# A change to a kernel

A Trainium2 kernel in raw Bass. Each change is traced through the code before it is run; then its result is given, and at the end why.

## The inputs

The reference program's inputs, by name, type and shape:

~~~text
dense_ctx: float32 [512, 16]
ids: int32 [512, 48]
tbl_0: float32 [1000, 32]
tbl_1: float32 [12500, 32]
tbl_2: float32 [1000, 32]
tbl_3: float32 [125000, 32]
tbl_4: float32 [1000, 32]
tbl_5: float32 [125000, 32]
tbl_6: float32 [1000, 32]
tbl_7: float32 [12500, 32]
tbl_8: float32 [12500, 32]
tbl_9: float32 [1000, 32]
tbl_10: float32 [1000, 32]
tbl_11: float32 [1000, 32]
tbl_12: float32 [125000, 32]
tbl_13: float32 [125000, 32]
tbl_14: float32 [1000, 32]
tbl_15: float32 [1250, 32]
tbl_16: float32 [125000, 32]
tbl_17: float32 [12500, 32]
tbl_18: float32 [1250, 32]
tbl_19: float32 [125000, 32]
tbl_20: float32 [1000, 32]
tbl_21: float32 [1000, 32]
tbl_22: float32 [1250, 32]
tbl_23: float32 [125000, 32]
tbl_24: float32 [12500, 32]
tbl_25: float32 [1000, 32]
tbl_26: float32 [12500, 32]
tbl_27: float32 [12500, 32]
tbl_28: float32 [1000, 32]
tbl_29: float32 [1000, 32]
tbl_30: float32 [1000, 32]
tbl_31: float32 [1000, 32]
tbl_32: float32 [1250, 32]
tbl_33: float32 [1000, 32]
tbl_34: float32 [1000, 32]
tbl_35: float32 [1000, 32]
tbl_36: float32 [1250, 32]
tbl_37: float32 [1000, 32]
tbl_38: float32 [1250, 32]
tbl_39: float32 [1000, 32]
tbl_40: float32 [1250, 32]
tbl_41: float32 [1250, 32]
tbl_42: float32 [1000, 32]
tbl_43: float32 [1000, 32]
tbl_44: float32 [1000, 32]
tbl_45: float32 [1000, 32]
tbl_46: float32 [1000, 32]
tbl_47: float32 [1000, 32]
W_top1: float32 [448, 512]
b_top1: float32 [512]
W_top2: float32 [512, 256]
b_top2: float32 [256]
W_top3: float32 [256, 1]
L0_rec_W1: float32 [2304, 128]
L0_rec_b1: float32 [128]
L0_rec_W2: float32 [6144, 128]
L0_rec_b2: float32 [128]
L0_rec_W3: float32 [6144, 128]
L0_rec_b3: float32 [128]
~~~

## The kernel

This version passes the check below. Parts that the changes do not touch are left out, as marked.

~~~python
from contextlib import ExitStack
import numpy as np
import concourse.bass as bass
import concourse.mybir as mybir
ROWS = [1000, 12500, 1000, 125000, 1000, 125000, 1000, 12500, 12500, 1000, 1000, 1000, 125000, 125000,
        1000, 1250, 125000, 12500, 1250, 125000, 1000, 1000, 1250, 125000, 12500, 1000, 12500, 12500,
        1000, 1000, 1000, 1000, 1250, 1000, 1000, 1000, 1250, 1000, 1250, 1000, 1250, 1250, 1000, 1000,
        1000, 1000, 1000, 1000]
F = len(ROWS)
E = 32
B = 512
P = 128
NB = B // P
TILES = NB * E
CTX = 16
SHIFTS = F // 2 + 1
PAIRS = F * (F + 1) // 2
KT = -(-PAIRS // P)
REST = PAIRS - (KT - 1) * P
COPIES = (0, 32, 64)
STACK = COPIES[-1] + REST
assert REST <= 32
Z = KT * P
Q = 4
BANKS = F // Q
RING = 5
HID1, HID2 = 512, 256
TAKES = ("ADADADADADAD", "DADADADADADD")
A_BANKS = [[n for n in range(BANKS) if t[n] == "A"] for t in TAKES]
D_BANKS = [[n for n in range(BANKS) if t[n] == "D"] for t in TAKES]
NA = [len(a) for a in A_BANKS]
PRODS, FMAS = [Q * len(a) for a in A_BANKS], [Q * len(d) for d in D_BANKS]
CHAINS = 2
SUMS = [n for n in NA]
ADDED = 2
CHUNKS = (1, 0, 2, 3)
PIECES = 4
SPREAD, GROUP, EARLY = 8, 12, 8
W1_SETUP = 8
KF = KT - 1
L1_PASSES = 3 * KF + 1
SETUP = W1_SETUP + 2 * BANKS
PAIR_BANK = (1, 0, 1)
PAIRS_AT = (12, 14, 17)
SCALE = 4
HALF_RANGE = 2.0 ** -13
SQUARE = 2.0 ** -8
TINY = 1e-30
TINY0 = 1e-15
EXPONENT = 0x7F800000
def build(nc, ids, tables, ctx_in, select, pairs_of, w_pair, w_pair_t, w2, w3, b_cin, wt1, bt1, wt2, bt2, wt3, out):
    f32, f16, i32, u32 = mybir.dt.float32, mybir.dt.float16, mybir.dt.int32, mybir.dt.uint32
    ALU, ACT, AX = mybir.AluOpType, mybir.ActivationFunctionType, mybir.AxisListType
    with ExitStack() as stack:
        def sb(name, shape, dt=f32):
            return stack.enter_context(nc.sbuf_tensor(name, shape, dt))
        def ps(name, shape, dt=f32):
            return stack.enter_context(nc.psum_tensor(name, shape, dt))
        def sem(name):
            return stack.enter_context(nc.semaphore(name))
        def wait(eng, s, value):
            if not (isinstance(value, int) and value <= 0):
                eng.wait_ge(s, value)
        ids_sb = sb("ids_sb", [P, NB, F], i32)
        emb = sb("emb", [P, NB, F, E])
        xx = sb("xx", [P, TILES, F])
        n0, n1 = NA[0] * Q * P, NA[1] * Q * P
        work = sb("work", [P, n0 + n1 + Z])
# ... lines 69 to 71 left out
        w1s = sb("w1s", [P, KT, P])
        w1b = sb("w1b", [P, KT, P])
        wsq = sb("wsq", [P, KT, P])
        w1h, w1l = sb("w1h", [P, KT, P], f16), sb("w1l", [P, KF, P], f16)
        zh, zl = sb("zh", [P, KF, P], f16), sb("zl", [P, KF, P], f16)
        wst, zst = w1h[:, KF, :], sb("zst", [P, P], f16)
        sel = sb("sel", [2 * F, Z], f16)
        member = sb("member", [P, KT, F])
        xs0 = sb("xs0", [P, 2, F])
        x0hl = sb("x0hl", [P, 2, P], f16)
        x0T = sb("x0T", [P, P], f16)
        mx0, sc0 = sb("mx0", [P, 2, 2]), sb("sc0", [P, 2])
        mp0, mpsq, msq = sb("mp0", [P, 2]), sb("mpsq", [P, 2]), sb("msq", [P, 2])
        whi = [sb(f"whi{l}", [P, F * P], f16) for l in (2, 3)]
        wlo = [sb(f"wlo{l}", [P, F * P], f16) for l in (2, 3)]
        bcin = sb("bcin", [P, 3, P])
        brow = sb("brow", [1, 3 * P])
        ones = sb("ones", [1, P])
        eye32 = sb("eye32", [P, P])
        eye16 = sb("eye16", [P, P], f16)
        wmax = sb("wmax", [P, 16])
        wmaxr = sb("wmaxr", [1, 6])
        wpow, winv = sb("wpow", [P, 2]), sb("winv", [P, 2])
        zunit = sb("zunit", [P, 1])
        xc = [sb(f"xc{l}", [P, 2, F]) for l in (2, 3)]
        hi = [sb(f"hi{l}", [P, P], f16) for l in (1, 2)]
        lo = [sb(f"lo{l}", [P, P], f16) for l in (1, 2)]
        xT = [sb(f"xT{l}", [P, 2, 2, P], f16) for l in (1, 2)]
        acc = [sb(f"acc{l}", [P, CHAINS * P]) for l in (2, 3)]
        part = [sb(f"part{l}", [P, Q * P]) for l in (2, 3)]
        rest = [sb(f"rest{l}", [P, 2 * P]) for l in (2, 3)]
        psum = [sb(f"psum{l}", [P, P]) for l in (2, 3)]
        msum = [sb(f"msum{l}", [P, P]) for l in (2, 3)]
        tot = [sb(f"tot{l}", [P, 2]) for l in (1, 2)]
        mp = [sb(f"mp{l}", [P, 1]) for l in (1, 2)]
        mpw = [sb(f"mpw{l}", [P, 1]) for l in (1, 2)]
        sc = [sb(f"sc{l}", [P, 1]) for l in (1, 2)]
        pooled = sb("pooled", [P, NB + 1, 3, P])
        low = sb("low", [P, NB, F + CTX])
        hT = sb("hT", [P, 4, B])
        wt1_sb = sb("wt1_sb", [P, 4, HID1])
        wt2_sb = sb("wt2_sb", [P, HID1 // P, HID2])
        wt3_sb = sb("wt3_sb", [P, HID2 // P])
        bt1_sb = sb("bt1_sb", [P, HID1 // P])
        bt2_sb = sb("bt2_sb", [P, HID2 // P])
        y_sb = sb("y_sb", [1, B])
        flat = xx[:].rearrange("p t w -> p (t w)")
        h1 = flat[:, 0:4 * B].rearrange("p (c n) -> p c n", n=B)
        h2 = flat[:, 4 * B:6 * B].rearrange("p (c n) -> p c n", n=B)
# ... lines 121 to 123 left out
        ends = ps("ends", [P, Q * P])
# ... lines 125 to 132 left out
        s_first = [sem(f"gathered0_{g}") for g in range(F // GROUP)]
        s_gather = [None] + [sem(f"gathered{b}") for b in range(1, NB)]
        s_const = sem("constants_ready")
        s_wchain, s_wpe, s_split = sem("weight_scale_steps"), sem("weight_scale_pe"), sem("weights_hi")
        s_setup = sem("setup_done")
        s_scaled = sem("weights_scaled_in_psum")
        s_xx = sem("xx_tiles")
        s_x0 = sem("x0_scale_steps")
        s_xs0, s_x0hi, s_x0lo = sem("x0_scaled"), sem("x0_hi"), sem("x0_lo")
        s_msq = sem("layer1_unit")
# ... lines 143 to 147 left out
        s_last = sem("last_sums")
        s_mpsq = sem("x0_unit_squared")
        s_l1 = sem("layer1_in_psum")
        s_m = [sem(f"merged{l}") for l in (2, 3)]
        s_pre = [sem(f"pre{l}") for l in (1, 2, 3)]
        s_relu = [sem(f"relu{l}") for l in (1, 2)]
        s_scale = [sem(f"scale{l}_steps") for l in (1, 2)]
        s_hi = [sem(f"hi{l}_ready") for l in (1, 2)]
        s_lo = [sem(f"lo{l}_ready") for l in (1, 2)]
# ... lines 157 to 161 left out
        s_pool = [sem(f"pooled{l}") for l in (1, 2, 3)]
        s_xc = [sem(f"xc{l}_ready") for l in (2, 3)]
        s_tt, s_tts, s_low, s_h1p, s_h1, s_h2p, s_h2, s_yp, s_ys, s_out = (
            sem(n) for n in ("hT_in_psum", "hT_saved", "low_ready", "h1_in_psum", "h1_ready", "h2_in_psum",
                             "h2_ready", "y_in_psum", "y_saved", "y_stored"))
        def bank_done(eng, layer, tile, n):
            if n in A_BANKS[layer]:
                wait(eng, s_prod[layer], tile * PRODS[layer] + Q * (A_BANKS[layer].index(n) + 1))
            else:
                wait(eng, s_fma[layer], tile * FMAS[layer] + Q * (D_BANKS[layer].index(n) + 1))
        def steps(eng, step):
            for v in range(-4, 1):
                step(v, v % 2)
            with eng.Fori(0, (TILES - 6) // 2) as pair:
                step(pair * 2 + 1, 1)
                step(pair * 2 + 2, 0)
            for v in range(TILES - 5, TILES):
                step(v, v % 2)
        def active(tile):
            return not isinstance(tile, int) or 0 <= tile < TILES
        block = stack.enter_context(nc.Block())
        @block.sync
        def _(sp):
# ... lines 185 to 204 left out
            def transpose_x0(t, parity):
                wait(sp, s_x0lo, t + 1)
                wait(sp, s_zt, t * 3)
                sp.dma_start(x0T[:], x0hl[:, parity, :], transpose=True).then_inc(s_x0t, 16)
            def transpose_x(l, t, parity):
                wait(sp, s_hi[l], t + 1)
                wait(sp, s_y[l], (t - 1) * BANKS)
                sp.dma_start(xT[l][:, parity, 0, :], hi[l][:], transpose=True).then_inc(s_xt[l], 16)
                wait(sp, s_lo[l], t + 1)
                sp.dma_start(xT[l][:, parity, 1, :], lo[l][:], transpose=True).then_inc(s_xt[l], 16)
            def step(v, parity):
                t0, t1, t3 = v + 3, v + 2, v
                if active(t0):
                    transpose_x0(t0, 1 - parity)
                if active(t3):
                    transpose_x(1, t3, parity)
                if active(t1):
                    transpose_x(0, t1, parity)
            for v in range(-4, TILES):
                step(v, v % 2)
            sp.wait_ge(s_ys, 1)
            sp.dma_start(out.rearrange("n a -> a n"), y_sb[:]).then_inc(s_out, 16)
            sp.wait_ge(s_out, 16)
        @block.gpsimd
        def _(pool):
            def gather(b, fields, landed=None):
                for f in fields:
                    pool.indirect_dma_start(
                        emb[:, b, f, :], None, tables[f],
                        bass.IndirectOffsetOnAxis(ap=ids_sb[:, b, f:f + 1], axis=0)).then_inc(landed or s_gather[b], 16)
            def spread(b, e0, n):
                t0 = b * E + e0
                src = emb[:, b, :, e0:e0 + n].rearrange("p f e -> p e f")
                pool.wait_ge(s_gather[b], 16 * F)
                pool.tensor_copy(xx[:, t0:t0 + n, :], src).then_inc(s_xx, n)
            pool.memset(x0hl[:], 0.0).then_inc(s_x0pad, 1)
            pool.memset(eye32[:], 0.0).then_inc(s_const, 1)
            pool.memset(eye16[:], 0.0).then_inc(s_const, 1)
            pool.memset(ones[:], 1.0).then_inc(s_const, 1)
            pool.wait_ge(s_const, 3)
            for m in (eye32, eye16):
                pool.affine_select(out=m[:], in_=m[:], compare_op=ALU.not_equal, fill=1.0, base=0,
                                   pattern=[[-1, P]], channel_multiplier=1).then_inc(s_const, 1)
            pool.wait_ge(s_ids, 16)
            for f, landed in zip(range(0, F, GROUP), s_first):
                gather(0, range(f, f + GROUP), landed)
            def written(layer, tile, m):
                wait(pool, s_prod[layer], tile * PRODS[layer] + (m + 1) * Q)
            def add_by_dma(layer, tile):
                p = prods[layer]
                written(layer, tile, 2 * ADDED - 1)
                pool.dma_start(p[:, 0:ADDED, :], p[:, ADDED:2 * ADDED, :], accum_op=ALU.add).then_inc(s_dma[layer], 16)
            def sum_rest(layer, tile):
                s, n = s_sum[layer], tile * SUMS[layer]
                a = prods[layer][:, 2 * ADDED, :]
                wait(pool, s, n)
                written(layer, tile, 2 * ADDED)
                for m in range(2 * ADDED + 1, NA[layer]):
                    written(layer, tile, m)
                    pool.tensor_tensor(part[layer][:], a, prods[layer][:, m, :], ALU.add).then_inc(s, 1)
                    a = part[layer][:]
                    n += 1
                    wait(pool, s, n)
                pool.tensor_tensor(rest[layer][:], a[:, 0:2 * P], a[:, 2 * P:4 * P], ALU.add).then_inc(s, 1)
# ... lines 269 to 287 left out
                    written(layer, tile, m)
                    wait(pool, s_last, m - 1)
                    pool.tensor_tensor(a[:], a[:], p[:, m, :], ALU.add).then_inc(s_last, 1)
                wait(pool, s_last, NA[layer] - 1)
                pool.tensor_tensor(a[:, 0:2 * P], a[:, 0:2 * P], a[:, 2 * P:4 * P], ALU.add).then_inc(s_last, 1)
                wait(pool, s_last, NA[layer])
                wait(pool, s_m[layer], tile)
                pool.tensor_tensor(psum[layer][:], a[:, 0:P], a[:, P:2 * P], ALU.add).then_inc(s_sum[layer], SUMS[layer])
            def squares_lo(t):
                wait(pool, s_zts, t * 3 + 3)
                pool.tensor_tensor(zl[:], zT[:, 0:KF, :], zh[:], ALU.subtract).then_inc(s_zl, 1)
            def x0_scaled(t):
                wait(pool, s_x0, t * 2 + SCALE)
                wait(pool, s_x0lo, t)
                pool.tensor_tensor(xs0[:], xx[:, bass.ds(t, 2), :], sc0[:].unsqueeze(2).to_broadcast([P, 2, F]),
                                   ALU.mult).then_inc(s_xs0, 2)
            def x0_lo(t):
                wait(pool, s_x0hi, t + 2)
                pool.tensor_tensor(x0hl[:, :, F:2 * F], xs0[:], x0hl[:, :, 0:F], ALU.subtract).then_inc(s_x0lo, 2)
            rows = [(b, f) for b in range(1, NB) for f in range(F)]
            columns = [(b, e) for b in range(1, NB) for e in range(0, E, SPREAD)]
            given_out = {"rows": 0, "columns": 0}
            def next_gather():
                if given_out["rows"] < len(rows):
                    b, f = rows[given_out["rows"]]
                    gather(b, (f,))
                    given_out["rows"] += 1
            def next_spread(asked):
                i = given_out["columns"]
                if i < len(columns) and asked >= columns[i][0] * F:
                    spread(*columns[i], SPREAD)
                    given_out["columns"] += 1
            def step(v, parity):
                t0, t2, t3 = v + 3, v + 1, v
                asked = given_out["rows"]
                if active(t3 - 1):
                    sum_all(1, t3 - 1)
                if active(t2):
                    add_by_dma(0, t2)
                if parity == 0 and active(v + 4):
                    x0_scaled(v + 4)
                if v > 0 and (parity == 1 or v <= EARLY):
                    next_gather()
                if active(t2):
                    sum_rest(0, t2)
                if parity == 0 and active(v + 4):
                    x0_lo(v + 4)
                if active(t2):
                    sum_all(0, t2)
                if active(t3) and t3 < TILES - 1:
                    add_by_dma(1, t3)
                if active(t0):
                    squares_lo(t0)
                if v > -4:
                    next_gather()
# ... lines 343 to 351 left out
        def _(pe):
            pe.wait_ge(s_const, 5)
            pe.wait_ge(s_in, 6 * 16)
            nc.tensor.matmul(misc[1][:, 0:3 * P], ones[:], brow[:], start=True, stop=True).then_inc(s_wpe, 1)
            pe.wait_ge(s_setup, 1)
            for k in range(KT):
# ... lines 358 to 363 left out
            pe.wait_ge(s_wchain, 13)
            nc.tensor.matmul(misc[1][:, 0:2], ones[:], wmaxr[:, 4:6], start=True, stop=True).then_inc(s_wpe, 1)
            pe.wait_ge(s_sel, 16)
            pe.wait_ge(s_setup, SETUP)
            def pair_sums(t, g):
                if g == 0:
                    wait(pe, s_x0t, (t + 1) * 16)
                    wait(pe, s_zst, t)
                elif g == 1:
                    wait(pe, s_pool[0], t + 1)
                else:
                    wait(pe, s_zts, t * 3 + 1)
                for k in range(4 * g, min(4 * g + 4, KT)):
                    ins = nc.tensor.matmul(misc[PAIR_BANK[g]][:, (k % 4) * P:(k % 4 + 1) * P],
                                           sel[:, k * P:(k + 1) * P], x0T[0:2 * F, :], start=True, stop=True)
                ins.then_inc(s_zt, 1)
            l1_passes = [(zh, w1h, k) for k in range(KF)] + [(zh, w1l, k) for k in range(KF)] + \
                [(zst, wst, None)] + [(zl, w1h, k) for k in range(KF)]
            def layer1(t, c):
                if c == 0:
                    wait(pe, s_zts, t * 3 + 3)
                for i in range(L1_PASSES * c // 5, L1_PASSES * (c + 1) // 5):
# ... lines 386 to 389 left out
                    z, w, k = l1_passes[i]
                    z, w = (z[0:STACK, :], w[0:STACK, :]) if k is None else (z[:, k, :], w[:, k, :])
                    ins = nc.tensor.matmul(misc[0][:, 0:P], z, w, start=i == 0, stop=i == L1_PASSES - 1)
                if c == 4:
                    ins.then_inc(s_l1, 1)
            def y_item(layer, t, m, parity):
                if m == 0:
                    wait(pe, s_xt[layer], (t + 1) * 32)
                dst = ybank[(layer * BANKS + m) % RING]
                cols = slice(m * Q * P, (m + 1) * Q * P)
                for i, (a, w) in enumerate(((0, whi), (0, wlo), (1, whi))):
                    ins = nc.tensor.matmul(dst[:], xT[layer][:, parity, a, :], w[layer][:, cols], start=i == 0, stop=i == 2)
                ins.then_inc(s_y[layer], 1)
            def bank_free(v, n):
                for back, first in ((0, n - RING), (1, 2 * BANKS - 1)):
                    for i in range(first, -1, -1):
                        layer, tile = i // BANKS, v + 1 - i // BANKS - back
                        if i % RING == n % RING and active(tile):
                            return bank_done(pe, layer, tile, i % BANKS)
            last = TILES - 1
            def turn(dst, src, rows):
                for b in range(NB):
                    ins = nc.tensor.transpose(dst[0:rows, b * P:(b + 1) * P], src(b), eye32[:])
                ins.then_inc(s_tt, 1)
            def hidden1(c, ms):
                pe.wait_ge(s_tts, CHUNKS.index(c) + 1)
                k = F + CTX if c == 0 else P
                for m in ms:
                    ins = nc.tensor.matmul(h1bank[m][:], wt1_sb[0:k, c, m * P:(m + 1) * P], hT[0:k, c, :],
                                           start=c == CHUNKS[0], stop=c == CHUNKS[-1])
                    if c == CHUNKS[-1]:
                        ins.then_inc(s_h1p, 1)
            def early_top():
                pe.wait_ge(s_top, 8 * 16)
                pe.wait_ge(s_pool[0], TILES + 1)
                bank_done(pe, 1, last - 1, 9)
                turn(ybank[1], lambda b: pooled[:, b, 0, :], P)
                pe.wait_ge(s_low, NB * PIECES)
                bank_done(pe, 1, last - 1, 8)
                turn(ybank[0], lambda b: low[:, b, :], F + CTX)
                wait(pe, s_zst, TILES)
                hidden1(1, (0, 1))
                hidden1(0, (0, 1))
            def step(v, parity):
                t0, t1, t2, t3 = v + 3, v + 2, v + 1, v
                for n in range(2 * BANKS):
                    if n in PAIRS_AT and active(t0):
                        pair_sums(t0, PAIRS_AT.index(n))
                    if 1 <= n < 6 and active(t1):
                        layer1(t1, n - 1)
                    if n == BANKS and isinstance(v, int) and v == last:
                        early_top()
                    layer, tile = (0, t2) if n < BANKS else (1, t3)
                    if active(tile):
                        bank_free(v, n)
# ... lines 445 to 473 left out
        def _(act):
            act.wait_ge(s_wchain, 16)
            for l in range(2):
                nc.scalar.activation(whi[l][:], raw[l], ACT.Copy, scale=winv[:, 0:1]).then_inc(s_split, 1)
                for n in range(BANKS):
                    i = l * BANKS + n
                    if i >= RING:
                        act.wait_ge(s_setup, W1_SETUP + i - RING + 1)
                    nc.scalar.activation(ybank[i % RING][:], raw[l][:, n * Q * P:(n + 1) * Q * P], ACT.Copy,
                                         scale=winv[:, 0:1]).then_inc(s_scaled, 1)
            act.wait_ge(s_setup, SETUP)
            act.wait_ge(s_x0pad, 1)
            def products(layer, t, m, parity):
                a = A_BANKS[layer].index(m)
                bank = ybank[(layer * BANKS + m) % RING]
                if a == 0:
                    wait(act, s_xc[layer], t + 1)
                wait(act, s_y[layer], t * BANKS + m + 1)
                wait(act, s_sum[layer], t * SUMS[layer])
                for k in range(Q):
                    j = m * Q + k
                    nc.scalar.activation(prods[layer][:, a, k * P:(k + 1) * P], bank[:, k * P:(k + 1) * P],
                                         ACT.Copy, scale=xc[layer][:, parity, j:j + 1]).then_inc(s_prod[layer], 1)
            def x0_hi(t):
                wait(act, s_xs0, t + 2)
                wait(act, s_x0t, t * 16)
                nc.scalar.activation(x0hl[:, :, 0:F], xs0[:], ACT.Copy).then_inc(s_x0hi, 2)
            def x0_unit(t):
                wait(act, s_x0, t * 2 + 3)
                wait(act, s_pre[0], t)
                nc.scalar.activation(mpsq[:], mp0[:], ACT.Square).then_inc(s_mpsq, 2)
                wait(act, s_mpsq, t + 2)
                nc.scalar.activation(msq[:], mpsq[:], ACT.Copy, scale=zunit[:]).then_inc(s_msq, 2)
            def square_pairs(t, g):
                wait(act, s_zt, t * 3 + g + 1)
                if g == 0:
                    wait(act, s_l1, t)
                    wait(act, s_zl, t)
                n = min(4, KF - 4 * g)
                if g == 2:
                    rest = misc[PAIR_BANK[g]][0:STACK, n * P:(n + 1) * P]
                    nc.scalar.activation(zst[0:STACK, :], rest, ACT.Square, scale=SQUARE)
                    nc.scalar.activation(misc[PAIR_BANK[g]][0:STACK, (n + 1) * P:(n + 2) * P], rest, ACT.Square,
                                         scale=SQUARE)
                nc.scalar.activation(zh[:, 4 * g:4 * g + n, :].rearrange("p t c -> p (t c)"),
                                     misc[PAIR_BANK[g]][:, 0:n * P], ACT.Square, scale=SQUARE)
                nc.scalar.activation(zT[:, 4 * g:4 * g + n, :].rearrange("p t c -> p (t c)"),
                                     misc[PAIR_BANK[g]][:, 0:n * P], ACT.Square, scale=SQUARE).then_inc(s_zts, 1)
            def relu(l, t):
                wait(act, s_pre[l], t + 1)
                wait(act, s_scale[l], t * SCALE)
                nc.scalar.activation(outp[l], outp[l], ACT.Relu, accum_out=tot[l][:, 0:1]).then_inc(s_relu[l], 1)
            def hi_part(l, t):
                wait(act, s_scale[l], t * SCALE + 4)
                wait(act, s_fma[l], (t - 1) * FMAS[l])
                wait(act, s_xt[l], t * 32)
                nc.scalar.activation(hi[l][:], outp[l], ACT.Copy, scale=sc[l][:]).then_inc(s_hi[l], 1)
            def columns(l, t, parity):
                nc.scalar.activation(xc[l][:, parity, :], xx[:, bass.ds(t, 1), :].rearrange("p a f -> p (a f)"),
                                     ACT.Copy, scale=mpw[l][:]).then_inc(s_xc[l], 1)
            def save_turned(c):
                k = F + CTX if c == 0 else P
                act.wait_ge(s_tt, CHUNKS.index(c) + 1)
                nc.scalar.activation(hT[0:k, c, :], turned[c][0:k, :], ACT.Copy).then_inc(s_tts, 1)
            def step(v, parity):
                t0, t1, t2, t3 = v + 3, v + 2, v + 1, v
                other = 1 - parity
                if isinstance(v, int) and v == TILES - 1:
                    for c in CHUNKS[:2]:
                        save_turned(c)
                for n in range(2 * BANKS):
                    if n in A_BANKS[0] and active(t2):
                        products(0, t2, n, other)
                    if n - BANKS in A_BANKS[1] and active(t3):
                        products(1, t3, n - BANKS, parity)
                    if n == 4 and active(t1):
                        relu(0, t1)
                    if n == 6 and parity == 1 and active(v + 3):
                        x0_unit(v + 3)
                    if n == 10 and parity == 0 and active(v + 4):
                        x0_hi(v + 4)
                    if n == 8 and active(t1):
                        hi_part(0, t1)
                        columns(0, t1, parity)
                    if n in PAIRS_AT and active(t0):
                        square_pairs(t0, PAIRS_AT.index(n))
                    if n == 22 and active(t2):
                        relu(1, t2)
                    if n == 3 and active(t3):
                        hi_part(1, t3)
                        columns(1, t3, parity)
            steps(act, step)
            for c in CHUNKS[2:]:
                save_turned(c)
            act.wait_ge(s_top, 8 * 16)
            for m in range(HID1 // P):
                act.wait_ge(s_h1p, m + 1)
                nc.scalar.activation(h1[:, m, :], h1bank[m][:], ACT.Relu, bias=bt1_sb[:, m:m + 1]).then_inc(s_h1, 1)
            for m in range(HID2 // P):
                act.wait_ge(s_h2p, m + 1)
                nc.scalar.activation(h2[:, m, :], h2bank[m][:], ACT.Relu, bias=bt2_sb[:, m:m + 1]).then_inc(s_h2, 1)
            act.wait_ge(s_yp, 1)
            nc.scalar.activation(y_sb[:], ybank[1][0:1, :], ACT.Copy).then_inc(s_ys, 1)
        @block.vector
        def _(dve):
            for l in range(3):
                nc.vector.memset(pooled[:, :, l, :], 0.0).then_inc(s_pool[l], 1)
            def raw_max(l):
                for c in range(4):
                    dve.wait_ge(s_w[l][c], 16)
                    n = F * P // 4
                    nc.vector.tensor_reduce(wmax[:, 4 * l + c:4 * l + c + 1], raw[l][:, c * n:(c + 1) * n], axis=AX.X,
                                            op=ALU.max, apply_absolute_value=True).then_inc(s_wchain, 1)
            dve.wait_ge(s_in, 6 * 16)
            nc.vector.tensor_tensor(w1s[:], w1s[:], w1b[:], ALU.add).then_inc(s_setup, 1)
            dve.wait_ge(s_setup, 1)
            nc.vector.tensor_scalar(wsq[:], w1s[:], 0.5, None, ALU.mult).then_inc(s_setup, 1)
            dve.wait_ge(s_wpe, 1)
            nc.vector.tensor_copy(bcin[:].rearrange("p l o -> p (l o)"), misc[1][:, 0:3 * P]).then_inc(s_setup, 1)
            raw_max(0)
            dve.wait_ge(s_wpe, 2)
            dve.wait_ge(s_setup, 2)
            nc.vector.scalar_tensor_tensor(wsq[0:F, 0, :], misc[0][0:F, 0:P], -0.5, w1s[0:F, 0, :], ALU.mult,
                                           ALU.add).then_inc(s_setup, 1)
            dve.wait_ge(s_setup, 4)
            nc.vector.tensor_reduce(wmax[:, 9:10], wsq[:].rearrange("p t o -> p (t o)"), axis=AX.X, op=ALU.max,
                                    apply_absolute_value=True).then_inc(s_wchain, 1)
            raw_max(1)
            dve.wait_ge(s_wchain, 9)
            nc.vector.tensor_reduce(wmax[:, 8:9], wmax[:, 0:8], axis=AX.X, op=ALU.max).then_inc(s_wchain, 1)
            dve.wait_ge(s_wpe, 3)
            nc.vector.tensor_reduce(wmaxr[:, 0:2], misc[0][0:1, 0:2 * P].rearrange("p (g n) -> p g n", g=2), axis=AX.X,
                                    op=ALU.max).then_inc(s_wchain, 1)
            dve.wait_ge(s_wchain, 11)
            nc.vector.tensor_scalar(wmaxr[:, 2:4], wmaxr[:, 0:2], TINY, HALF_RANGE, ALU.max, ALU.mult).then_inc(s_wchain, 1)
            dve.wait_ge(s_wchain, 12)
            nc.vector.tensor_scalar(wmaxr[:, 4:6].bitcast(u32), wmaxr[:, 2:4].bitcast(u32), EXPONENT, None,
                                    ALU.bitwise_and).then_inc(s_wchain, 1)
            dve.wait_ge(s_wpe, 4)
            nc.vector.tensor_copy(wpow[:], misc[1][:, 0:2]).then_inc(s_wchain, 1)
            dve.wait_ge(s_wchain, 14)
            nc.vector.reciprocal(winv[:], wpow[:]).then_inc(s_wchain, 1)
            nc.vector.tensor_scalar(zunit[:], wpow[:, 1:2], SQUARE ** -2, None, ALU.mult).then_inc(s_wchain, 1)
            dve.wait_ge(s_wchain, 15)
            nc.vector.tensor_scalar(wsq[:], wsq[:], winv[:, 1:2], None, ALU.mult).then_inc(s_setup, 1)
            dve.wait_ge(s_setup, 5)
            nc.vector.tensor_copy(w1h[:], wsq[:]).then_inc(s_setup, 1)
            dve.wait_ge(s_setup, 6)
            nc.vector.tensor_tensor(w1l[:], wsq[:, 0:KF, :], w1h[:, 0:KF, :], ALU.subtract).then_inc(s_setup, 1)
            rows = slice(COPIES[2], COPIES[2] + REST)
            nc.vector.tensor_tensor(wst[rows, :], wsq[rows, KF, :], wst[rows, :], ALU.subtract).then_inc(s_setup, 1)
            for i in range(2 * BANKS):
                l, n = i // BANKS, i % BANKS
                cols = slice(n * Q * P, (n + 1) * Q * P)
                dve.wait_ge(s_scaled, i + 1)
                nc.vector.tensor_tensor(wlo[l][:, cols], ybank[i % RING][:], whi[l][:, cols],
                                        ALU.subtract).then_inc(s_setup, 1)
            def spread(g, e0, e1):
                fields = slice(g * GROUP, (g + 1) * GROUP)
                return nc.vector.tensor_copy(xx[:, e0:e1, fields], emb[:, 0, fields, e0:e1].rearrange("p f e -> p e f"))
            for g in range(F // GROUP - 1):
                dve.wait_ge(s_first[g], 16 * GROUP)
                spread(g, 0, E)
            dve.wait_ge(s_first[F // GROUP - 1], 16 * GROUP)
            for e0, e1 in ((0, 4), (4, E)):
                spread(F // GROUP - 1, e0, e1).then_inc(s_xx, e1 - e0)
            def x0_scale(t, i):
                s, done = s_x0, t * 2
                if i == 0:
                    wait(dve, s_xx, t + 2)
                    nc.vector.tensor_reduce(mx0[:, 0, :], xx[:, bass.ds(t, 2), :], axis=AX.X, op=ALU.max,
                                            apply_absolute_value=True).then_inc(s, 1)
                elif i == 1:
                    wait(dve, s, done + 1)
                    nc.vector.tensor_scalar(mx0[:, 1, :], mx0[:, 0, :], TINY0, HALF_RANGE, ALU.max, ALU.mult).then_inc(s, 1)
                elif i == 2:
                    wait(dve, s, done + 2)
                    wait(dve, s_msq, t)
                    nc.vector.tensor_scalar(mp0[:].bitcast(u32), mx0[:, 1, :].bitcast(u32), EXPONENT, None,
                                            ALU.bitwise_and).then_inc(s, 1)
                else:
                    wait(dve, s, done + 3)
                    wait(dve, s_xs0, t)
                    nc.vector.reciprocal(sc0[:], mp0[:]).then_inc(s, 1)
            def stacked_lo(t):
                rows = slice(COPIES[1], COPIES[1] + REST)
                wait(dve, s_zts, t * 3 + 3)
                nc.vector.tensor_tensor(zst[rows, :], misc[PAIR_BANK[2]][rows, 2 * P:3 * P], zst[rows, :],
                                        ALU.subtract).then_inc(s_zst, 1)
            def fma(layer, t, q, parity):
                m, k = D_BANKS[layer][q // Q], q % Q
                j, c = m * Q + k, k % CHAINS
                if q == 0:
                    wait(dve, s_xc[layer], t + 1)
                if k == 0:
                    wait(dve, s_y[layer], t * BANKS + m + 1)
# ... lines 670 to 672 left out
                if q == 0:
                    ins = nc.vector.scalar_tensor_tensor(mine, y, col, bcin[:, layer + 1, :], ALU.mult, ALU.add)
                elif q < CHAINS:
                    ins = nc.vector.tensor_scalar(mine, y, col, None, ALU.mult)
                else:
                    wait(dve, s_fma[layer], t * FMAS[layer] + q - CHAINS + 1)
                    dst = chain_end[layer][c] if q >= FMAS[layer] - CHAINS else mine
                    ins = nc.vector.scalar_tensor_tensor(dst, y, col, mine, ALU.mult, ALU.add)
                ins.then_inc(s_fma[layer], 1)
            def merge(layer, t, i):
                if i == 0:
                    wait(dve, s_fma[layer], (t + 1) * FMAS[layer] - 1)
                    wait(dve, s_sum[layer], (t + 1) * SUMS[layer])
                    nc.vector.tensor_tensor(msum[layer][:], chain_end[layer][0], psum[layer][:],
                                            ALU.add).then_inc(s_m[layer], 1)
                else:
                    wait(dve, s_fma[layer], (t + 1) * FMAS[layer])
                    wait(dve, s_m[layer], t + 1)
                    nc.vector.tensor_tensor(outp[layer + 1], chain_end[layer][1], msum[layer][:],
                                            ALU.add).then_inc(s_pre[layer + 1], 1)
            def pre1(t, parity):
                wait(dve, s_l1, t + 1)
                wait(dve, s_msq, t + 1)
                nc.vector.scalar_tensor_tensor(outp[0], outp[0], msq[:, parity:parity + 1], bcin[:, 0, :], ALU.mult,
                                               ALU.add).then_inc(s_pre[0], 1)
            def scale(l, t, i):
                s, done = s_scale[l], t * SCALE
                if i == 0:
                    wait(dve, s_relu[l], t + 1)
                    nc.vector.tensor_scalar(tot[l][:, 1:2], tot[l][:, 0:1], TINY, HALF_RANGE, ALU.max,
                                            ALU.mult).then_inc(s, 1)
                elif i == 1:
                    wait(dve, s, done + 1)
                    nc.vector.tensor_scalar(mp[l][:].bitcast(u32), tot[l][:, 1:2].bitcast(u32), EXPONENT, None,
                                            ALU.bitwise_and).then_inc(s, 1)
                elif i == 2:
                    wait(dve, s, done + 2)
                    wait(dve, s_hi[l], t)
                    nc.vector.reciprocal(sc[l][:], mp[l][:]).then_inc(s, 1)
                else:
                    wait(dve, s_xc[l], t)
                    nc.vector.tensor_scalar(mpw[l][:], mp[l][:], wpow[:, 0:1], None, ALU.mult).then_inc(s, 1)
            def lo_part(l, t):
                wait(dve, s_hi[l], t + 1)
                wait(dve, s_xt[l], t * 32)
                nc.vector.scalar_tensor_tensor(lo[l][:], outp[l], sc[l][:], hi[l][:], ALU.mult,
                                               ALU.subtract).then_inc(s_lo[l], 1)
            def over_e(l, t):
                wait(dve, s_pre[l], t + 1)
                wait(dve, s_pool[l], t + 1)
                dst = pooled[:, bass.ds(t >> 5, 1), l, :].rearrange("p a o -> p (a o)")
                nc.vector.scalar_tensor_tensor(dst, outp[l], 0.0, dst, ALU.max, ALU.add).then_inc(s_pool[l], 1)
            def x0_over_e(b, i):
                fields = slice(i * F // PIECES, (i + 1) * F // PIECES)
                nc.vector.tensor_reduce(low[:, b, fields], emb[:, b, fields, :], axis=AX.X, op=ALU.add).then_inc(s_low, 1)
            def step(v, parity):
                t1, t2, t3 = v + 2, v + 1, v
                other = 1 - parity
                for n in range(2 * BANKS):
# ... lines 732 to 734 left out
                    for k in range(Q):
                        if active((t2, t3)[layer]):
                            fma(layer, (t2, t3)[layer], D_BANKS[layer].index(m) * Q + k, (other, parity)[layer])
                        if n == 1 and parity == 0 and active(v + 4):
                            x0_scale(v + 4, k)
                        if n == 5 and active(t3):
                            if k == 0:
                                lo_part(1, t3)
                            if k == 1:
                                over_e(1, t3)
                        if n == 3 and k == 3 and active(t1):
                            pre1(t1, parity)
                        if n == 7 and active(t1):
                            scale(0, t1, k)
                        if n == 9 and k % 2 == 0 and active(t3 - 1):
                            merge(1, t3 - 1, k // 2)
                        if n == 9 and active(t1):
                            if k == 1:
                                lo_part(0, t1)
                            if k == 3:
                                over_e(0, t1)
                        if n == 11 and k == 0 and active(t3 - 1):
                            over_e(2, t3 - 1)
                        if n == 20 and k % 2 == 1 and active(t2):
                            merge(0, t2, k // 2)
                        if n == 22 and k == 0 and active(t1 + 1):
                            stacked_lo(t1 + 1)
                        if n == 23 and active(t2):
                            scale(1, t2, k)
                    if n == 14 and isinstance(v, int) and TILES - 3 - NB * PIECES <= v < TILES - 3:
                        x0_over_e(*divmod(v - TILES + 3 + NB * PIECES, PIECES))
            end = TILES - 4 - NB * PIECES
            for v in range(-4, 1):
                step(v, v % 2)
            with dve.Fori(0, end // 2) as pair:
                step(pair * 2 + 1, 1)
                step(pair * 2 + 2, 0)
            for v in range(end // 2 * 2 + 1, TILES):
                step(v, v % 2)
            for i in range(2):
                merge(1, TILES - 1, i)
            over_e(2, TILES - 1)
def pair_rows():
    pairs = [(i, (i + d) % F) for d in range(SHIFTS) for i in range(F)][:PAIRS]
    first = np.array([i * F + j for i, j in pairs])
    second = np.array([j * F + i for i, j in pairs])
    return first, second
def kernel(**inputs):
    import concourse.bacc as bacc
# ... lines 784 to 786 left out
    def given(name, a):
        a = np.ascontiguousarray(a)
        arrays[name] = a
        return nc.dram_tensor(name, a.shape, mybir.dt.from_np(a.dtype), kind="ExternalInput").ap()
    first, second = pair_rows()
    w1 = np.asarray(inputs["L0_rec_W1"])
    def copied(a):
        for c in COPIES[1:]:
            a[Z - P + c:Z - P + c + REST] = a[Z - P:Z - P + REST]
        return a
    def by_tile(a):
        return a.reshape(KT, P, -1).transpose(1, 0, 2)
    def weights(rows, off_diagonal):
        w = np.zeros((Z, P), w1.dtype)
        w[off_diagonal:PAIRS] = w1[rows[off_diagonal:]]
        return by_tile(copied(w))
    members = np.zeros((Z, F), np.float32)
    members[np.arange(PAIRS), first // F] = 1
# ... lines 805 to 823 left out
    out = nc.dram_tensor("out", (B, 1), mybir.dt.float32, kind="ExternalOutput").ap()
    build(nc, ids, tables, *args, out)
    result = run_bass_kernel_spmd(nc, [arrays], core_ids=[0])
    return result.results[0]["out"]
~~~

## The check

Each version is built for the chip and then run in the instruction-level simulator with its race detector on. The run must end, and the outputs must be finite and agree with the reference within bounds. A version can fail by a data race, a semaphore race, a deadlock, NaN or inf, wrong values, a read of memory that it has not written, or a refusal by the build. The simulator fills memory that was never written with NaN and refuses most reads of bytes that still belong to an earlier tile.

## Change 1, to the kernel above

~~~diff
--- before.py
+++ after.py
@@ -42,11 +42,11 @@
 SETUP = W1_SETUP + 2 * BANKS
 PAIR_BANK = (1, 0, 1)
 PAIRS_AT = (12, 14, 17)
-SCALE = 4
+SCALE, SCALE0 = 2, 4
 HALF_RANGE = 2.0 ** -13
 SQUARE = 2.0 ** -8
 TINY = 1e-30
-TINY0 = 1e-15
+TINY0 = 1e-20
 EXPONENT = 0x7F800000
 def build(nc, ids, tables, ctx_in, select, pairs_of, w_pair, w_pair_t, w2, w3, b_cin, wt1, bt1, wt2, bt2, wt3, out):
     f32, f16, i32, u32 = mybir.dt.float32, mybir.dt.float16, mybir.dt.int32, mybir.dt.uint32
@@ -81,7 +81,7 @@
         x0hl = sb("x0hl", [P, 2, P], f16)
         x0T = sb("x0T", [P, P], f16)
         mx0, sc0 = sb("mx0", [P, 2, 2]), sb("sc0", [P, 2])
-        mp0, mpsq, msq = sb("mp0", [P, 2]), sb("mpsq", [P, 2]), sb("msq", [P, 2])
+        mpsq, msq = sb("mpsq", [P, 2]), sb("msq", [P, 2])
         whi = [sb(f"whi{l}", [P, F * P], f16) for l in (2, 3)]
         wlo = [sb(f"wlo{l}", [P, F * P], f16) for l in (2, 3)]
         bcin = sb("bcin", [P, 3, P])
@@ -103,8 +103,6 @@
         psum = [sb(f"psum{l}", [P, P]) for l in (2, 3)]
         msum = [sb(f"msum{l}", [P, P]) for l in (2, 3)]
         tot = [sb(f"tot{l}", [P, 2]) for l in (1, 2)]
-        mp = [sb(f"mp{l}", [P, 1]) for l in (1, 2)]
-        mpw = [sb(f"mpw{l}", [P, 1]) for l in (1, 2)]
         sc = [sb(f"sc{l}", [P, 1]) for l in (1, 2)]
         pooled = sb("pooled", [P, NB + 1, 3, P])
         low = sb("low", [P, NB, F + CTX])
@@ -236,7 +234,7 @@
                 t0 = b * E + e0
                 src = emb[:, b, :, e0:e0 + n].rearrange("p f e -> p e f")
                 pool.wait_ge(s_gather[b], 16 * F)
-                pool.tensor_copy(xx[:, t0:t0 + n, :], src).then_inc(s_xx, n)
+                pool.tensor_scalar(xx[:, t0:t0 + n, :], src, wpow[:, 0:1], None, ALU.mult).then_inc(s_xx, n)
             pool.memset(x0hl[:], 0.0).then_inc(s_x0pad, 1)
             pool.memset(eye32[:], 0.0).then_inc(s_const, 1)
             pool.memset(eye16[:], 0.0).then_inc(s_const, 1)
@@ -297,7 +295,7 @@
                 wait(pool, s_zts, t * 3 + 3)
                 pool.tensor_tensor(zl[:], zT[:, 0:KF, :], zh[:], ALU.subtract).then_inc(s_zl, 1)
             def x0_scaled(t):
-                wait(pool, s_x0, t * 2 + SCALE)
+                wait(pool, s_x0, t * 2 + SCALE0)
                 wait(pool, s_x0lo, t)
                 pool.tensor_tensor(xs0[:], xx[:, bass.ds(t, 2), :], sc0[:].unsqueeze(2).to_broadcast([P, 2, F]),
                                    ALU.mult).then_inc(s_xs0, 2)
@@ -501,7 +499,7 @@
             def x0_unit(t):
                 wait(act, s_x0, t * 2 + 3)
                 wait(act, s_pre[0], t)
-                nc.scalar.activation(mpsq[:], mp0[:], ACT.Square).then_inc(s_mpsq, 2)
+                nc.scalar.activation(mpsq[:], mx0[:, :, 1], ACT.Square, scale=winv[:, 0:1]).then_inc(s_mpsq, 2)
                 wait(act, s_mpsq, t + 2)
                 nc.scalar.activation(msq[:], mpsq[:], ACT.Copy, scale=zunit[:]).then_inc(s_msq, 2)
             def square_pairs(t, g):
@@ -524,13 +522,13 @@
                 wait(act, s_scale[l], t * SCALE)
                 nc.scalar.activation(outp[l], outp[l], ACT.Relu, accum_out=tot[l][:, 0:1]).then_inc(s_relu[l], 1)
             def hi_part(l, t):
-                wait(act, s_scale[l], t * SCALE + 4)
+                wait(act, s_scale[l], (t + 1) * SCALE)
                 wait(act, s_fma[l], (t - 1) * FMAS[l])
                 wait(act, s_xt[l], t * 32)
                 nc.scalar.activation(hi[l][:], outp[l], ACT.Copy, scale=sc[l][:]).then_inc(s_hi[l], 1)
             def columns(l, t, parity):
                 nc.scalar.activation(xc[l][:, parity, :], xx[:, bass.ds(t, 1), :].rearrange("p a f -> p (a f)"),
-                                     ACT.Copy, scale=mpw[l][:]).then_inc(s_xc[l], 1)
+                                     ACT.Copy, scale=tot[l][:, 1:2]).then_inc(s_xc[l], 1)
             def save_turned(c):
                 k = F + CTX if c == 0 else P
                 act.wait_ge(s_tt, CHUNKS.index(c) + 1)
@@ -630,7 +628,8 @@
                                         ALU.subtract).then_inc(s_setup, 1)
             def spread(g, e0, e1):
                 fields = slice(g * GROUP, (g + 1) * GROUP)
-                return nc.vector.tensor_copy(xx[:, e0:e1, fields], emb[:, 0, fields, e0:e1].rearrange("p f e -> p e f"))
+                return nc.vector.tensor_scalar(xx[:, e0:e1, fields], emb[:, 0, fields, e0:e1].rearrange("p f e -> p e f"),
+                                               wpow[:, 0:1], None, ALU.mult)
             for g in range(F // GROUP - 1):
                 dve.wait_ge(s_first[g], 16 * GROUP)
                 spread(g, 0, E)
@@ -641,20 +640,16 @@
                 s, done = s_x0, t * 2
                 if i == 0:
                     wait(dve, s_xx, t + 2)
-                    nc.vector.tensor_reduce(mx0[:, 0, :], xx[:, bass.ds(t, 2), :], axis=AX.X, op=ALU.max,
-                                            apply_absolute_value=True).then_inc(s, 1)
+                    nc.vector.tensor_reduce(mx0[:, :, 0], xx[:, bass.ds(t, 2), :], axis=AX.X, op=ALU.max,
+                                            apply_absolute_value=True).then_inc(s, 2)
                 elif i == 1:
-                    wait(dve, s, done + 1)
-                    nc.vector.tensor_scalar(mx0[:, 1, :], mx0[:, 0, :], TINY0, HALF_RANGE, ALU.max, ALU.mult).then_inc(s, 1)
-                elif i == 2:
                     wait(dve, s, done + 2)
                     wait(dve, s_msq, t)
-                    nc.vector.tensor_scalar(mp0[:].bitcast(u32), mx0[:, 1, :].bitcast(u32), EXPONENT, None,
-                                            ALU.bitwise_and).then_inc(s, 1)
-                else:
+                    nc.vector.tensor_scalar(mx0[:, :, 1], mx0[:, :, 0], TINY0, HALF_RANGE, ALU.max, ALU.mult).then_inc(s, 1)
+                elif i == 2:
                     wait(dve, s, done + 3)
                     wait(dve, s_xs0, t)
-                    nc.vector.reciprocal(sc0[:], mp0[:]).then_inc(s, 1)
+                    nc.vector.reciprocal(sc0[:], mx0[:, :, 1]).then_inc(s, 1)
             def stacked_lo(t):
                 rows = slice(COPIES[1], COPIES[1] + REST)
                 wait(dve, s_zts, t * 3 + 3)
@@ -699,19 +694,13 @@
                 s, done = s_scale[l], t * SCALE
                 if i == 0:
                     wait(dve, s_relu[l], t + 1)
+                    wait(dve, s_xc[l], t)
                     nc.vector.tensor_scalar(tot[l][:, 1:2], tot[l][:, 0:1], TINY, HALF_RANGE, ALU.max,
                                             ALU.mult).then_inc(s, 1)
                 elif i == 1:
                     wait(dve, s, done + 1)
-                    nc.vector.tensor_scalar(mp[l][:].bitcast(u32), tot[l][:, 1:2].bitcast(u32), EXPONENT, None,
-                                            ALU.bitwise_and).then_inc(s, 1)
-                elif i == 2:
-                    wait(dve, s, done + 2)
                     wait(dve, s_hi[l], t)
-                    nc.vector.reciprocal(sc[l][:], mp[l][:]).then_inc(s, 1)
-                else:
-                    wait(dve, s_xc[l], t)
-                    nc.vector.tensor_scalar(mpw[l][:], mp[l][:], wpow[:, 0:1], None, ALU.mult).then_inc(s, 1)
+                    nc.vector.reciprocal(sc[l][:], tot[l][:, 1:2]).then_inc(s, 1)
             def lo_part(l, t):
                 wait(dve, s_hi[l], t + 1)
                 wait(dve, s_xt[l], t * 32)
~~~

### Trace

1. Hunks in order.
 - Constants: `SCALE` goes from 4 to 2, `SCALE0 = 4` is new, and `TINY0` goes from 1e-15 to 1e-20.
 - Buffers: `mp0`, `mp` and `mpw` are removed.
 - Pool `spread`: the copy becomes `tensor_scalar` by `wpow[:, 0:1]`, writing `xx` and raising `s_xx`.
 - `x0_scaled`: waits on `s_x0` with `SCALE0`.
 - `x0_unit`: squares `mx0[:, :, 1]` with scale `winv[:, 0:1]`.
 - `hi_part`: waits for `(t + 1) * SCALE`. `columns` reads `tot[l][:, 1:2]`.
 - Vector `spread`: multiplies by `wpow`.
 - `x0_scale`: three instructions, increments 2, 1, 1, `mx0` indexed the other way.
 - `scale`: two instructions, with the `s_xc` wait moved to i == 0.

2. Who writes `wpow` before the Vector `spread` reads it? The `s_wchain` increments, all from Vector, count 4 + 1 + 4 + 1 + 1 + 1 + 1 = 13, then the `wpow` copy makes 14, `winv` 15 and `zunit` 16. Vector executes `dve.wait_ge(s_wchain, 15)` before the setup casts, and `spread` comes after them. That also excludes the stale per-partition scalar which the Trainium skill's Vector engine page warns of for a same-engine read without a semaphore.

3. Does Pool have an order to `wpow`? Its `spread` waits only for `s_gather[b]`. `next_spread` gives out nothing until `asked >= columns[i][0] * F`, at least 48 row gathers. Those are handed out over many steps after v = -4. From v = -1, `add_by_dma(0, 0)` waits on `s_prod[0]` through `written`. The `products` come after `act.wait_ge(s_wchain, 16)`, which needs all sixteen Vector increments. So the chain Vector → `s_wchain` → ACT → `s_prod` → Pool stands before any Pool spread. `wpow` is never rewritten afterwards in the printed lines.

4. Are the operands legal? `pool.tensor_scalar` reads SBUF `emb` as [P, 8, 48], a [P, 1] fp32 SBUF scalar, and writes SBUF `xx`. No PSUM is involved. The Vector form is three-dimensional too. `mx0[:, :, 0]` is [P, 2] with step 2 elements, and the reduction of [P, 2, F] over X gives [P, 2]. ACT takes a [P, 1] scale, and `tot[l][:, 1:2]` is such an operand. Nothing here breaks a rule.

5. Semaphore `s_x0`, by hand. For t = 0, the reduce brings 2, the clamp waits for 2 and gives 3, the reciprocal waits for 3 and gives 4. For t = 2, done = 4, the values are 6, 7, 8. For t = 126, done = 252, the last is 256. `x0_unit` waits `t * 2 + 3`, which means the clamp is complete. `x0_scaled` waits `t * 2 + 4`, the reciprocal. All increments are from Vector in order. At k = 3 no branch matches, so nothing is issued.

6. Reuse of `mx0`. Can the clamp for t = 2 overwrite what ACT still squares for t = 0? It has `wait(dve, s_msq, t)`, and `s_msq` reaches 2 only after `wait(act, s_mpsq, t + 2)` saw the Square complete. The reduce for the next pair has no such wait, and its columns now interleave with those ACT reads. It writes bytes 0-3 and 8-11; ACT reads 4-7 and 12-15, so they are disjoint. Even under a coarse range view there is order: `x0_unit(T)` is at v = T-3, n = 6, and in that same step Vector's `scale(1, t2)` at n = 23 waits for ACT's `relu` of n = 22, behind the `s_mpsq` wait. The next reduce is at v = T-2, n = 1. That closes both views. The reciprocal's own `sc0` is guarded by `s_xs0 >= t`.

7. `scale` with SCALE = 2. For t = 0: clamp gives 1, reciprocal gives 2. `hi_part` waits 2 and `relu(l, 1)` waits 2. For t = 60: done = 120, values 121 and 122, and `hi_part` waits 122. For t = 127: 256. k = 2 and 3 issue nothing.

8. Readers of `tot[:, 1:2]`. Is it ready for `columns(l, t)`? ACT has already passed `hi_part`'s wait for both steps. Is it overwritten early? The clamp of tile t waits `s_xc >= t`, so `columns(l, t-1)` has completed. The reciprocal of t-1 is an earlier Vector instruction, and `hi_part(t-1)` needed its increment before `s_hi` could reach t. The relu's accumulator goes to column 0, held back by `s_scale >= 2t`, after the clamp that reads column 0. `sc` is rewritten only after `s_hi >= t`; its Vector reader `lo_part` is earlier in the FIFO, and its completion precedes the X transpose whose `y_item` results the later work waits on.

9. Could the earlier `s_xc` wait deadlock? For l = 0 at v, n = 7, Vector needs `columns(0, t1-1)`, done by ACT in step v-1 at n = 8. For l = 1 at n = 23 it needs `columns(1, t3)`, done by ACT at n = 3 of the same step, while `s_relu` already requires n = 22. Both lie behind things Vector must wait for anyway. At t = 0 the wait is void. The clamp waiting on `s_msq` one slot earlier changes nothing in the cycle structure, since the awaited unit belongs to the pair before.

10. Values: is `wpow` carried through once everywhere? `xx` now holds x·w. `columns` gives x·w·m, as `mpw` gave. `xs0 = xx / mx` cancels w. `mpsq = (mx · winv)²` gives m² without w. `x0_over_e` reads `emb`, which is unscaled. `wpow` is a power of two by the EXPONENT mask, so both factors are exact.

11. Scales that are not powers of two. The reciprocal and the products each add fp32 rounding near 1e-7. hi and lo are split from the product x·sc, so lo holds the remainder of the same number up to that rounding. Largest `xs0` becomes 2^13 where it was below 2^14; a pair sum is at most 2^14, times 2^-8 is 64, squared 4096, inside fp16. The layer scales have x ≤ sum, hence at most 8192. No overflow.

12. Small inputs: the floor 1e-20 · 2^-13 is about 1.2e-24, reciprocal about 8e23, finite. With weights near 0.05, `wpow` is about 2^-18, so usual `mx0` values stay far above the floor, and the floor times `winv` is about 3e-19, squared about 1e-37. The TINY floor gives a reciprocal near 8e33, finite, times zeros.

13. Removed names: `mp0`, `mp` and `mpw` have no printed use left. Parts of `fma`, `layer1`, `step`, `sum_all`, `sum_last` and `kernel` are hidden; nothing is assumed of them.

14. Weighing: no fault was met. The riskiest new access is Pool reading `wpow` without a wait of its own, closed by `act.wait_ge(s_wchain, 16)` ahead of the products that `written` waits for. Next is the reuse of `tot[:, 1:2]`, closed by `wait(dve, s_xc[l], t)`. Forecast: the version should pass, with a small remainder for precision and the hidden lines.

Verdict before the run: it passes the check (chance of passing: 87 in 100).

### Result

The version failed with a data race.

~~~text
PsumBankConflict: PSUM bank conflict (core 0): Activation READ(ends) and the earlier DVE WRITE(ends) both use PSUM bank 7, partitions 0-31, and nothing orders them: the earlier instruction is DVE instruction #170 and engine Activation is only synchronized with DVE instructions through #168.
Prior Instruction I-9894 : DVE TensorScalarPtr wait:S[fmas3]>=26 out=[dt.float32@ends_set+384:[[512, 128], [1, 128]]] in=[dt.float32@y3_set+384:[[512, 128], [1, 128]], dt.float32@xc3_set+47:[[96, 128], [1, 1]], dt.float32@acc3_set+128:[[256, 128], [1, 128]]] op0=AluOpType.mult reverse0=False op1=AluOpType.add reverse1=False apply_transpose=False is_tensor_scalar_addr=False is_scalar_tensor_tensor=True is_tensor_tensor_scan=False negate_second_output=False  update:S[fmas3]++1
Current Instruction I-8793 : ACT Activation wait:S[xT2_ready]>=R[Activation_tmp_8790] out=[dt.float16@hi2_set:[[128, 128], [1, 128]]] in=[dt.float32@ends_set:[[512, 128], [1, 128]], 0, dt.float32@sc2_set:[[1, 128], [1, 1]], 0] func=ActivationFunctionType.Copy  update:S[hi2_ready]++1
~~~

## Trying a fix

Activation reads `ends[0:128]` in `hi_part(1, t)`. The earlier instruction is Vector's fma writing `ends+384`; its wait `fmas3>=26` gives q = 27, tile 0, because `FMAS[1]` is 28. `chain_end` takes q = 26 and 27, issued at n = 23, k = 2 and 3. Formerly `scale(1, t2, 3)` followed q = 27 and made the count that `hi_part(1, 1)` awaited. Now `scale` ends at k = 1, #168; q = 26 and 27 follow as #169 and #170. The new `(t + 1) * SCALE` wait covers neither. A repair must put the last increment behind q = 27. With no other wait added, the clamp must stay before q = 26, since its `s_relu` wait also keeps those writes behind `relu(1, t2)`. Running `scale` at k = 1 and 3 gives both. At n = 7 no fma writes `ends`, so `scale(0, ...)` needs no move.

~~~diff
--- before.py
+++ after.py
@@ -749,6 +749,6 @@
                         if n == 22 and k == 0 and active(t1 + 1):
                             stacked_lo(t1 + 1)
-                        if n == 23 and active(t2):
-                            scale(1, t2, k)
+                        if n == 23 and k % 2 == 1 and active(t2):
+                            scale(1, t2, k // 2)
                     if n == 14 and isinstance(v, int) and TILES - 3 - NB * PIECES <= v < TILES - 3:
                         x0_over_e(*divmod(v - TILES + 3 + NB * PIECES, PIECES))
~~~

The clamp at k = 1 waits for relu before q = 26 writes the bank, and the reciprocal at k = 3 follows q = 27, so `hi_part(1, ...)` again stands behind both writes. Each tile still adds 2 to `s_scale[1]`, and the reciprocal waits only for the earlier `hi_part`, so no cycle appears. The remaining risk is a fault in precision or a left-out line that this race hid; it looks small. Chance of passing: 88 in 100.

The patched version passed the check.

The pass confirms that the placement at k = 1 and 3 orders this case; the patched version was not run on a chip. It cures the fault and keeps the change. `hi_part(1, ...)` gives up starting before q = 26 and 27. "A repair must" is false: `wait(act, s_fma[1], t * FMAS[1])` in `hi_part(1, t)` alone would order the pair too. The same wait for layer 0 would deadlock: `hi_part(0, t1)` would wait for the fma of n = 11, while Vector at n = 9 waits in `lo_part(0, t1)` for that `hi_part`. The try also rests on left-out lines: those that map n = 23 to layer 1's bank 11, and the definition of `chain_end`. The message shows only that q = 27 writes `ends`. "Waits only for the earlier `hi_part`" is false: `wait(dve, s, done + 1)` stands there too.

## Why change 1 failed

The PSUM page of the Trainium skill gives the rule: two engines may not touch one bank and partition quadrant unordered, even in different columns. Before the change, Vector's in-order queue supplied the order through the `mpw` step, whose increment came last.

A chip could be harmed too: that page reports `PSUM_COLLISION` and wrong read data for such pairs when they overlap. Whether these two would overlap in time was not run.

The trace in hindsight. Step 7 is the miss. It says "`hi_part` waits 2" and "k = 2 and 3 issue nothing", and it checks only whether the increments reach the awaited numbers. It assumed the wait had no duty beyond `sc`. Step 9 likewise asked only about deadlock. Neither placed the Vector instructions of n = 23 in order, though the printed loop calls `fma` before `scale(1, t2, k)` for each k. The weak `s_fma` wait in `hi_part` then shows the loss of cover. That `chain_end` lies in the bank of `outp[1]` is not in the printed code, but `ends` was the bank to suspect.

Step 6 also overreaches. For T = 0, at v = -3, `scale(1, t2)` is inactive, so its ordering argument through n = 23 fails there. Besides the disjoint bytes, order there comes from `stacked_lo(0)` at n = 22 of that step: it waits for `s_zts` to reach 3, which ACT raises at n = 17, behind the `s_mpsq` wait. The step's conclusion stands, but not by the link it names.

To carry over. When a change drops the later increments of a semaphore that another engine awaits, list what the producer issued between the new last increment and the old one, and check what each such instruction reads and writes, by PSUM bank and quadrant or by SBUF bytes, against the accesses of the waiter and of what follows it. Where they conflict and nothing else still orders them, they have to be ordered again, for example by another wait or, as here, by moving the last increment behind them.
